# A change to a kernel

A Trainium2 kernel in raw Bass. Each change is traced through the code before it is run; then its result is given, and at the end why.

## The inputs

From the reference program:

~~~python
kernel_name = 'mk_seq_postln_d1_jaxref_r8_17b564'
~~~

The reference program's inputs, by name, type and shape:

~~~text
L0_attn_x: float32 [16, 512, 128]
L0_attn_Wz: float32 [128, 256]
L0_attn_Win: float32 [128, 648]
L0_attn_Wzg: float32 [256, 512]
L0_attn_Wout: float32 [512, 128]
L0_attn_dt_bias: float32 [8]
L0_attn_A_log: float32 [8]
L0_attn_D_param: float32 [8]
L0_ffn_P_w: float32 [64, 128]
L0_ffn_U1: float32 [12, 64]
L0_ffn_U2: float32 [12, 64]
L0_ffn_U3: float32 [12, 64]
L0_ffn_W1: float32 [12, 512, 128]
L0_ffn_W2: float32 [12, 128, 512]
L0_ffn_b2: float32 [12, 128]
~~~

## The kernel

This version passes the check below. Parts that the changes do not touch are left out, as marked.

~~~python
from contextlib import ExitStack
import numpy as np
import concourse.bass as bass
from concourse import mybir
F32 = mybir.dt.float32
F32R = mybir.dt.float32r
I32 = mybir.dt.int32
U32 = mybir.dt.uint32
ALU = mybir.AluOpType
ACT = mybir.ActivationFunctionType
AX = mybir.AxisListType
P = 128
D = 128
NB, T = 16, 512
NC = T // P
H, HD, NS = 8, 64, 64
NQ = H // 2
# ... lines 18 to 30 left out
MIX_USES = (
# ... lines 32 to 34 left out
    + [(f"zg{q}", "zg", q + 1) for q in range(NQ)]
    + [("X3", "Xd", 4), ("st01", "state", 2), ("st2", "state", 3)]
    + [(f"y{q}", "gated", q + 1) for q in range(NQ)]
# ... lines 38 to 66 left out
def layer_program(nc, x, Wz, Win, Wzg, Wout, dt_bias, A_log, D_param, P_w, U1T, U2T, U3T, W1T, W2T, b2, out):
    ctx = ExitStack()
    with ctx:
# ... lines 70 to 78 left out
        wout = sb("wout", [P, NQ, D])
# ... lines 80 to 86 left out
        x_in = sb("x_in", [P, NC, D])
# ... lines 88 to 95 left out
        S, St = sb("S", [P, NC - 1, NQ * HD]), sb("St", [P, NQ * HD])
# ... lines 97 to 100 left out
        zg = sb("zg", [P, NQ, T])
# ... lines 102 to 106 left out
        total = sb("total", [P, NC * NQ])
# ... lines 108 to 116 left out
        x1 = fbuf[:, 0, :].rearrange("p (c d) -> p c d", c=NC)
# ... lines 118 to 137 left out
        for name, n in dict(
            ps_xT=1, xT=1, xT_lo=1, ps_dtB=1, dt_raw=1, dt_v=15, dt_s=2, dt_q=1, a_split=1, ps_BC=1, BC=1,
            ps_z=NK, tanh=NK, silu=NK, silu_hi=NK, silu_lo=NK, ps_X=NC, Xd=NC, ps_zg=NQ, zg=NQ,
            ps_dA=1, dA=1, ecum=1, ps_G=1, Gm=1, ps_ends=1, ends=1, end_dt=1, Xde=NC - 1,
            ps_st=2, state=NC - 1, st_tmp=NC - 2, ctd=NQ, scan=H, G_dt=H, W=H,
            ps_yq=NQ, gated=NQ, ps_out=1, v=1,
            ln1_v=7, ln1_s=2, x1=1, ps_x1T=1, x1T=1, ps_lg=1, lg=1, rt_v=8, rt_s=1, dw=1, ps_dwT=1, dwT=1,
# ... lines 145 to 150 left out
        product("x_in", 1, 16)
# ... lines 152 to 154 left out
        for n in range(2):
            product(f"row_in{n}", E // 2, 16)
            product(f"seg_in{n}", H // 2, 16, 1)
            product(f"ctd_in{n}", NQ, 16)
        sems = {n: ctx.enter_context(nc.semaphore("set_" + n)) for n in
                ("win", "wz", "wzg", "wbdt", "small", "decay_par", "ring0", "ring1", "ring2", "ring3",
                 "late0", "late1", "late2", "late3", "late4", "late5", "diag", "seg0", "seg1", "seg2", "seg3", "b2_zero", "b2_in", "x_first", "wzg_hi", "w_hi", "w_hi_v", "w_lo0", "w_lo1",
                 "ident", "masks", "cast", "chain", "alog", "neg_a", "ps_r", "router", "pad", "zero")}
        waited = {}
        def wait(eng, name, b, k=None):
            p = prods[name]
            v = (b.off - p.start) * p.n * p.step + (p.n if k is None else k) * p.step
            seen = waited.setdefault(id(eng), {})
            if (b.reg is None and v <= 0) or seen.get(name, -10**9) >= v:
                return
            seen[name] = v
            eng.wait_ge(p.sem, v if b.reg is None else b.reg * (p.n * p.step) + v)
            if eng is SP:
                alone(SP)
# ... lines 174 to 216 left out
        PE, DVE, AC, PO, SP = nc.tensor, nc.vector, nc.scalar, nc.gpsimd, nc.sync
# ... lines 218 to 225 left out
        def setup(eng):
            if eng is SP:
                SP.dma_start(x_in[:, :, :], x[0].rearrange("(c p) d -> p c d", p=P)).then_inc(prods["x_in"].sem, 16)
# ... lines 229 to 231 left out
                SP.dma_start(neg_a[:, :], A_log.partition_broadcast(P)).then_inc(sems["decay_par"], 16)
                SP.dma_start(d_b[:, :], D_param.partition_broadcast(P)).then_inc(sems["decay_par"], 16)
                SP.dma_start(st_wzg, Wzg.rearrange("(k p) n -> p k n", p=P)).then_inc(sems["wzg"], 16)
                SP.wait_ge(sems["pad"], 5)
                SP.dma_start(dA_dram.rearrange("h (c t) -> (h c) t", t=P), cum_t[0:H * NC, :]).then_inc(sems["zero"], 16)
                SP.dma_start(pw, P_w[:, :]).then_inc(sems["small"], 16)
                for r, u in enumerate((U1T, U2T, U3T)):
                    SP.dma_start(ut[:, r * E:(r + 1) * E], u[:, :]).then_inc(sems["small"], 16)
                load_w(SP, range(RING))
                SP.dma_start(acc[:, :, :], x_rows(Batch(None, 1))).then_inc(sems["x_first"], 16)
                SP.dma_start(wout[:, :, :], Wout.rearrange("(q p) n -> p q n", p=P)).then_inc(sems["small"], 16)
            if eng is PO:
                PO.memset(ident4[:, :], 0.0).then_inc(sems["ident"], 1)
                PO.wait_ge(sems["ident"], 1)
                PO.affine_select(out=ident4[:, :], in_=ident4[:, :], compare_op=ALU.not_equal, fill=1.0, base=0,
                                 pattern=[[0, NC], [-1, P]], channel_multiplier=1).then_inc(sems["ident"], 1)
                PO.memset(wbdt[:, :], 0.0).then_inc(sems["pad"], 1)
                PO.memset(ut, 0.0).then_inc(sems["pad"], 1)
                PO.memset(rows[:, :], 0.0).then_inc(sems["pad"], 1)
                PO.memset(BT[:, :], 0.0).then_inc(sems["pad"], 1)
                PO.memset(cum_t[:, :], 0.0).then_inc(sems["pad"], 1)
                for m in (upper[:, :], strict):
                    PO.memset(m, 1.0).then_inc(sems["masks"], 1)
                PO.memset(dwpad[:, :, :], 0.0).then_inc(sems["masks"], 1)
                PO.iota(iota_i[:, :], pattern=[[1, E]], base=0, channel_multiplier=0).then_inc(sems["masks"], 1)
                PO.wait_ge(sems["masks"], 4)
                PO.affine_select(out=upper[:, :], in_=upper[:, :], compare_op=ALU.is_ge, fill=0.0, base=0,
                                 pattern=[[1, P]], channel_multiplier=-1).then_inc(sems["masks"], 1)
                PO.affine_select(out=strict, in_=strict, compare_op=ALU.is_gt, fill=0.0, base=0,
                                 pattern=[[-1, P]], channel_multiplier=1).then_inc(sems["masks"], 1)
            if eng is DVE:
                DVE.wait_ge(sems["win"], 16)
                DVE.wait_ge(sems["pad"], 1)
                round_rest(1, st_win[:, 0:2 * NS], wbc_hi[:, :], wbc_lo[:, :])
                DVE.tensor_copy(wbdt[:, 0:NS], st_win[:, 0:NS]).then_inc(sems["wbdt"], 1)
                DVE.tensor_copy(wbdt[:, NS:NS + H], st_win[:, 2 * NS:2 * NS + H]).then_inc(sems["wbdt"], 1)
            if eng is PE:
                PE.wait_ge(sems["ident"], 2)
            if eng is AC:
                AC.preload_act_table_set(LOG_EXP)
                AC.wait_ge(sems["pad"], 5)
        def setup_z(eng):
            if eng is DVE:
                DVE.wait_ge(sems["wz"], 16)
                round_rest(2, st_wz, wz_hi[:, :], wz_lo[:, :])
                round_rest(3, st_win[:, 2 * NS + H:], wx_hi[:, :], wx_lo[:, :])
            if eng is PE:
                PE.wait_ge(sems["cast"], 1)
                PE.wait_ge(sems["wbdt"], 2)
        def setup_masks(eng):
            if eng is DVE:
                DVE.wait_ge(sems["masks"], 6)
                DVE.wait_ge(sems["ident"], 2)
                DVE.tensor_copy(strict_r[:, :], strict).then_inc(sems["cast"], 1)
                DVE.tensor_copy(iota_e[:, :], iota_i[:, :]).then_inc(sems["cast"], 1)
                DVE.tensor_copy(unit[:, :], ident4[:, :]).then_inc(sems["cast"], 1)
                DVE.wait_ge(sems["decay_par"], 48)
        def setup_zg(eng):
            if eng is AC:
                AC.wait_ge(sems["wzg"], 16)
                AC.activation(wzg_hi[:, :, :], st_wzg, ACT.Copy, scale=0.5).then_inc(sems["wzg_hi"], 1)
            if eng is DVE:
                DVE.wait_ge(sems["wzg_hi"], 1)
                DVE.scalar_tensor_tensor(wzg_lo[:, :, :], st_wzg, 0.5, wzg_hi[:, :, :].bitcast(F32),
                                         ALU.mult, ALU.subtract).then_inc(sems["cast"], 1)
# ... lines 297 to 303 stand in the diff
        def w_tile(k):
            if k < E:
                return W1T[:, k, :], w1_hi[:, k, :], w1_lo[:, k, :]
            kc, g = divmod(k - E, NG)
            cols = slice(g * T, (g + 1) * T)
            return W2T[kc * P:(kc + 1) * P, cols], w2_hi[:, kc, cols], w2_lo[:, kc, cols]
        def w_stage(k):
            if k < N1:
                return fbuf[:, k % RING, :], sems[f"ring{k % RING}"], 16 * (k // RING + 1)
            slot = late_slot[k - N1]
            return late_stage[slot], sems[f"late{slot}"], 16 * late_slot[:k - N1 + 1].count(slot)
        def w_before(k):
            if k < N1:
                return k - RING
            same = [j for j in range(N1, k) if late_slot[j - N1] == late_slot[k - N1]]
            return same[-1] if same else -1
        def on_dve(k):
            return k in LO_V
        def rests(k):
            return sum(on_dve(j) == on_dve(k) for j in range(k + 1))
        def load_w(eng, ks):
            for k in ks:
                at, landed, n = w_stage(k)
                if eng is SP:
                    old = w_before(k)
                    if old >= 0:
                        if old >= NHP:
                            SP.wait_ge(sems["w_hi"], old - NHP + 1)
                        SP.wait_ge(sems["w_lo1" if on_dve(old) else "w_lo0"], rests(old))
                        SP.wait_ge(landed, n - 16)
                    SP.dma_start(at, w_tile(k)[0]).then_inc(landed, 16)
        def split_w(eng, ks):
            for k in ks:
                _, hi, lo = w_tile(k)
                at, landed, n = w_stage(k)
                if k < NHP:
                    if eng is DVE:
                        DVE.wait_ge(landed, n)
                        DVE.tensor_copy(hi, at).then_inc(sems["w_hi_v"], 1)
                        DVE.wait_ge(sems["w_hi_v"], k + 1)
                elif eng is AC:
                    AC.wait_ge(landed, n)
                    AC.copy(hi, at).then_inc(sems["w_hi"], 1)
                if eng is (DVE if on_dve(k) else PO):
                    if k >= NHP:
                        eng.wait_ge(sems["w_hi"], k - NHP + 1)
                    eng.tensor_tensor(lo, at, hi.bitcast(F32), ALU.subtract).then_inc(sems["w_lo1" if on_dve(k) else "w_lo0"], 1)
        def load_b2(eng):
            if eng is PO:
                wait(PO, "scan", Batch(None, 0))
                PO.memset(b2_sb[:, :, :], 0.0).then_inc(sems["b2_zero"], 1)
            if eng is SP:
                SP.wait_ge(sems["b2_zero"], 1)
                for c in range(NC):
                    SP.dma_start(b2_sb[B2ROW + c:B2ROW + E * NC:NC, c, :], b2[:, :]).then_inc(sems["b2_in"], 16)
        def first_weights_ready(eng):
            if eng in (PE, DVE, AC):
                eng.wait_ge(sems["w_lo0"], rests(N1 - 1))
                eng.wait_ge(sems["w_lo1"], len(LO_V))
                eng.wait_ge(sems["w_hi"], N1 - NHP)
        def second_weights_ready(eng):
            if eng is PE:
                PE.wait_ge(sems["b2_in"], 16 * NC)
            if eng in (PE, AC, DVE):
                eng.wait_ge(sems["w_lo0"], rests(NW - 1))
# ... lines 369 to 386 left out
        def mix_x(eng, b, early=False, parts=(0, 1)):
            if eng is PE:
                if early:
                    PE.wait_ge(sems["x_first"], 16)
                else:
                    wait(PE, "x_in", b)
                xs = acc if early else x_in
                ps = mix_bank(b, "xT")
                for c in range(NC):
                    last = PE.transpose(ps[:, tok(c)], xs[:, c, :], ident[:, :])
                sig("ps_xT", last)
            if eng is AC:
                wait(AC, "ps_xT", b)
                wait(AC, "ps_X" if early else "ps_yq", b.prev())
                if 0 in parts:
                    AC.copy(xT_hi[:, :], bank_of("xT", b)[:, :])
                if 1 in parts:
                    sig("xT", AC.copy(xT[:, :], bank_of("xT", b)[:, :]))
            if eng is DVE:
                wait(DVE, "xT", b)
                wait(DVE, "ps_X" if early else "ps_yq", b.prev())
                sig("xT_lo", DVE.tensor_tensor(xT_lo[:, :], xT[:, :], xT_hi[:, :].bitcast(F32), ALU.subtract))
        def mix_dt(eng, b):
            if eng is PE:
                wait(PE, "xT", b)
                ps = mix_bank(b, "dtB")
                for c in range(NC):
                    last = PE.matmul(ps[:, c * P:c * P + NS + H], xT[:, tok(c)], wbdt[:, :], start=True, stop=True)
                sig("ps_dtB", last)
            ps = bank_of("dtB", b)[:, :].rearrange("p (c n) -> p c n", c=NC)
            e, u, den, one, m, q = (dt_s[:, n, :] for n in range(6))
            flat = delta[:, :, :].rearrange("p c h -> p (c h)")
            if eng is AC:
                wait(AC, "ps_dtB", b)
                wait(AC, "ps_st", b.prev())
                AC.copy(B_tok[:, :, :], ps[:, :, 0:NS])
                wait(AC, "G_dt", b.prev())
                sig("dt_raw", AC.copy(delta[:, :, :], ps[:, :, NS:NS + H]))
        def mix_step(eng, b, on=PO, table=True, parts=(0, 1)):
            e, u, den, one, m, q = (dt_s[:, n, :] for n in range(6))
            flat = delta[:, :, :].rearrange("p c h -> p (c h)")
            if eng is AC:
                if table:
                    AC.preload_act_table_set(LOG_EXP)
                wait(AC, "dt_v", b, 4)
                sig("dt_s", AC.activation(e, e, ACT.Exp))
                wait(AC, "dt_v", b, 5)
                sig("dt_s", AC.activation(m, u, ACT.Ln))
            if eng is DVE and on is PO:
                wait(DVE, "dt_v", b, 8)
                sig("dt_q", DVE.reciprocal(q, den))
            if eng is on:
                n = [0 if 0 in parts else 4]
                def step(ins):
                    link(on, "dt_v", b, ins, n)
                    alone(on)
            if eng is on and 0 in parts:
                wait(on, "dt_raw", b)
                step(on.tensor_tensor(delta[:, :, :], delta[:, :, :], bias_b[:, :].unsqueeze(1).to_broadcast([P, NC, H]),
                                      ALU.add))
                step(on.tensor_scalar(e, flat, 0.0, None, ALU.min))
                step(on.tensor_scalar(flat, flat, 0.0, None, ALU.max))
                step(on.tensor_tensor(e, e, flat, ALU.subtract))
            if eng is on and 1 in parts:
                wait(on, "dt_s", b, 1)
                alone(on)
                step(on.tensor_scalar(u, e, 1.0, None, ALU.add))
                step(on.tensor_scalar(den, u, -1.0, None, ALU.add))
                step(on.tensor_scalar(one, den, 0.0, None, ALU.is_equal))
                step(on.tensor_tensor(den, den, one, ALU.add))
                if on is DVE:
                    sig("dt_q", DVE.reciprocal(q, den))
                wait(on, "dt_q", b)
                step(on.tensor_tensor(q, q, e, ALU.mult))
                wait(on, "dt_s", b, 2)
                step(on.tensor_tensor(q, q, m, ALU.mult))
                step(on.tensor_tensor(one, one, e, ALU.mult))
                step(on.tensor_tensor(q, q, one, ALU.add))
                step(on.tensor_tensor(flat, flat, q, ALU.add))
                wait(on, "ps_ends", b.prev())
                wait(on, "ps_dA", b.prev())
                step(on.tensor_tensor(a, delta[:, :, :], neg_a[:, :].unsqueeze(1).to_broadcast([P, NC, H]), ALU.mult))
                step(on.tensor_copy(a_hi[:, :, :], a))
                sig("a_split", on.tensor_tensor(a_lo[:, :, :], a, a_hi[:, :, :].bitcast(F32), ALU.subtract))
# ... lines 471 to 482 left out
        def mix_load_next(eng, b):
            if eng is SP:
                wait(SP, "ps_xT", b)
                wait(SP, "x1", b)
                sig("x_in", SP.dma_start(x_in[:, :, :], x_rows(Batch(b.reg, b.off + 1))))
# ... lines 488 to 508 left out
        def mix_silu_split(eng, b, on=PO):
# ... lines 510 to 518 left out
        def mix_X(eng, b, cs, on=DVE):
# ... lines 520 to 527 left out
        def mix_zg(eng, b, ns=range(NQ)):
            for q in ns:
                if eng is PE:
                    wait(PE, "silu_lo", b)
                    ps = mix_bank(b, f"zg{q}")
                    w = slice(q * P, (q + 1) * P)
                    sig("ps_zg", mm3(ps[:, :], [(wzg_hi[:, k, w], wzg_lo[:, k, w], sp_hi[:, k, :], sp_lo[:, k, :])
                                                for k in range(NK)]))
                if eng is AC:
                    wait(AC, "ps_zg", b, q + 1)
                    wait(AC, "ps_out", b.prev())
                    sig("zg", AC.copy(zg[:, q, :], bank_of(f"zg{q}", b)[:, :]))
        R1 = slice(0, H * NC)
        def mix_rates(eng, b, start=True):
# ... lines 542 to 592 left out
        def mix_ends(eng, b):
# ... lines 594 to 601 left out
            if eng is AC:
# ... lines 603 to 606 left out
                for j in range(2):
                    n = slice(j * NS, (j + 1) * NS)
                    sums = bank_of("rates", b)[n, P + 64:P + 64 + NC * H].rearrange("p (q j c) -> p j c q", q=NQ, j=2)
# ... lines 610 to 623 left out
        def mix_states(eng, b):
            N = NQ * HD
# ... lines 626 to 637 left out
            if eng is DVE:
                for c, (use, at, k) in enumerate(place):
# ... lines 640 to 644 left out
                    else:
                        wait(DVE, "state", b, c)
                        sig("st_tmp", DVE.tensor_tensor(
                            St[:, :].rearrange("p (q n) -> p q n", n=HD), S[:, c - 1, :].rearrange("p (q n) -> p q n", n=HD),
                            total[:, c * NQ:(c + 1) * NQ].unsqueeze(2).to_broadcast([P, NQ, HD]), ALU.mult))
# ... lines 650 to 670 left out
        def mix_decay(eng, b, h):
# ... lines 672 to 681 left out
                sig("scan", DVE.tensor_tensor_scan(W, first_seg[h % 4] if first(b) else seg_b[h % 2][:, :], unit[:, :], 0.0, ALU.mult, ALU.add))
            ahead = 4 if first(b) else 2
            if eng is SP and h + ahead < H:
                wait(SP, "scan", b, h + 1)
                seg_row(b, h + ahead)
            if eng is PO:
                wait(PO, "scan", b, h + 1)
                wait(PO, "G_dt" if first(b) else "G_skip", b, h + 1)
                sig("W", PO.tensor_tensor(W, W, Gh[h % 2][:, :, :].rearrange("p c t -> p (c t)"), ALU.mult))
        def mix_from_start(eng, b, q):
            if eng is DVE:
                wait(DVE, f"ctd_in{q % 2}", b, 2 * (q // 2 + 1))
                wait(DVE, "BC", b)
                sig("ctd", DVE.tensor_tensor(ctd[:, q % 2, :], ctd[:, q % 2, :], CT[:, P:T], ALU.mult))
        def skip_tables(eng):
            if eng is PO:
                PO.wait_ge(sems["decay_par"], 48)
                for n in range(2):
                    PO.tensor_tensor(row_b[n][:, :].rearrange("p (h t) -> p h t", h=NC),
                                     ident4[:, :].rearrange("p (h t) -> p h t", h=NC),
                                     d_b[:, n * NC:(n + 1) * NC].unsqueeze(2).to_broadcast([P, NC, P]),
                                     ALU.mult).then_inc(sems["diag"], 1)
        def mix_y_skip(eng, b, q):
            if eng is PE:
                ps = mix_bank(b, f"y{q}")
                PE.wait_ge(sems["diag"], 2)
                wait(PE, "Xd", b)
                for c in range(NC):
                    for j in range(2):
                        h = 2 * q + j
                        PE.matmul(ps[j * HD:(j + 1) * HD, tok(c)], Xd[:, c, h * HD:(h + 1) * HD],
                                  row_b[h // NC][:, tok(h % NC)], start=(c == 0), stop=False)
        def mix_y(eng, b, q):
            if eng is PE:
                ps = mix_bank(b, f"y{q}")
                wait(PE, "W", b, 2 * q + 2)
                for c in range(NC):
                    for j in range(2):
                        h = 2 * q + j
                        at = j * T + c * P
                        PE.matmul(ps[j * HD:(j + 1) * HD, tok(c)], Xd[:, c, h * HD:(h + 1) * HD],
                                  Wt[:, q % 2, at:at + P], start=(c == 0 and not first(b)), stop=False)
                wait(PE, "state", b)
                wait(PE, "ctd", b, q + 1)
                alone(PE)
                for c in range(1, NC):
                    for j in range(2):
                        n = slice(j * NS, (j + 1) * NS)
                        last = PE.matmul(ps[j * HD:(j + 1) * HD, tok(c)], S[n, c - 1, q * HD:(q + 1) * HD],
                                         ctd[n, q % 2, (c - 1) * P:c * P],
                                         start=False, stop=c == NC - 1)
                sig("ps_yq", last)
            if eng is SP and q + 2 < NQ:
                start_row(b, q + 2)
            if eng is DVE:
                wait(DVE, "ps_yq", b, q + 1)
                wait(DVE, "zg", b, q + 1)
                sig("gated", DVE.tensor_tensor(zg[:, q, :], bank_of(f"y{q}", b)[:, :], zg[:, q, :], ALU.mult))
        def mix_out(eng, b):
            if eng is PE:
                wait(PE, "gated", b)
                ps = mix_bank(b, "out")
                for c in range(NC):
                    for q in range(NQ):
                        last = PE.matmul(ps[:, tok(c)], zg[:, q, tok(c)], wout[:, q, :], start=(q == 0), stop=(q == NQ - 1))
                sig("ps_out", last)
            if eng is DVE:
                wait(DVE, "ps_out", b)
                sig("v", DVE.tensor_tensor(x_in[:, :, :], bank_of("out", b)[:, :].rearrange("p (c d) -> p c d", c=NC),
                                           x_in[:, :, :], ALU.add))
        def norm_stats(eng, b, pre, src):
            veps, lnv, r0 = (nrm[:, k, :] for k in range(3))
            if eng is DVE:
                n = [0]
                for c in range(NC):
                    last = DVE.bn_stats(st6[:, c, :], src[:, c, :])
                link(DVE, pre + "_v", b, last, n)
                alone(DVE)
                for c in range(NC):
                    last = DVE.bn_aggr(mv[:, c, :], st6[:, c, :])
                link(DVE, pre + "_v", b, last, n)
                sig(pre + "_v", DVE.tensor_scalar(veps, mv[:, :, 1], LN_EPS, None, ALU.add))
        def norm_root(eng, b, pre):
            veps, lnv, r0 = (nrm[:, k, :] for k in range(3))
            if eng is AC:
                wait(AC, pre + "_v", b, 3)
                sig(pre + "_s", AC.activation(lnv, veps, ACT.Ln))
                wait(AC, pre + "_s", b, 1)
                sig(pre + "_s", AC.activation(r0, lnv, ACT.Exp, scale=-0.5))
        def norm_apply(eng, b, pre, src, dst, done, before_write):
            veps, lnv, r0, t0, t1, rstd = (nrm[:, k, :] for k in range(6))
            if eng is DVE:
                n = [3]
                wait(DVE, pre + "_v", b, 3)
                wait(DVE, pre + "_s", b)
                link(DVE, pre + "_v", b, DVE.tensor_tensor(t0, r0, r0, ALU.mult), n)
                link(DVE, pre + "_v", b, DVE.tensor_tensor(t1, t0, veps, ALU.mult), n)
                link(DVE, pre + "_v", b, DVE.tensor_scalar(t0, t1, -0.5, 1.5, ALU.mult, ALU.add), n)
                link(DVE, pre + "_v", b, DVE.tensor_tensor(rstd, r0, t0, ALU.mult), n)
                before_write()
                for c in range(NC):
                    last = DVE.tensor_scalar(dst[:, c, :], src[:, c, :], mv[:, c, 0:1], rstd[:, c:c + 1],
                                             ALU.subtract, ALU.mult)
                sig(done, last)
                wait(DVE, done, b)
        def route_norm(eng, b):
            route_stats(eng, b)
            route_scale(eng, b)
        def route_stats(eng, b, table=True):
            if eng is DVE:
                wait(DVE, "v", b)
            norm_stats(eng, b, "ln1", x_in)
            if eng is AC and table:
                AC.preload_act_table_set(LOG_EXP)
            norm_root(eng, b, "ln1")
        def route_scale(eng, b):
            norm_apply(eng, b, "ln1", x_in, x1, "x1", lambda: wait(DVE, "acc", b.prev()))
        def route_transpose(eng, b):
            if eng is PE:
                wait(PE, "x1", b)
                wait(PE, "acc", b.prev())
                for c in range(NC):
                    last = PE.transpose(rb[:, tok(c)], x1[:, c, :], ident[:, :])
                sig("ps_x1T", last)
            if eng is AC:
                wait(AC, "ps_x1T", b)
                wait(AC, "ps_lg", b.prev())
                sig("x1T", AC.copy(x1T, rb[:, :]))
        def route_logits(eng, b, on=AC):
            if eng is PE:
                wait(PE, "x1T", b)
                ps = mix_bank(b, "lg")
                for c in range(NC):
                    last = PE.matmul(ps[:, c * P:c * P + NR * E], x1T[:, tok(c)], router[:, :], start=True, stop=True)
                sig("ps_lg", last)
            if eng is on:
# ... lines 818 to 897 left out
        def expert_split(eng, b, e, parts=(0, 1)):
# ... lines 899 to 954 left out
        def expert_b2(eng, b):
# ... lines 956 to 959 left out
            if eng is DVE:
# ... lines 961 to 963 left out
                sig("acc", DVE.tensor_tensor(acc[:, :, :], rb[:, :].rearrange("p (c d) -> p c d", c=NC), x1, ALU.add))
                wait(DVE, "acc", b)
        def expert_out(eng, b, c, gs=range(NG)):
# ... lines 967 to 976 left out
                    def gelu_ready(k):
                        if m == 0:
                            wait(PE, ("gelu_lo", "gelu_lo_v")[k % 2], b, k // 2 + 1)
                    sig("ps_y", mm3(hb[m % NH][:, :], [(sp_hi[:, k, tok(c)], sp_lo[:, k, tok(c)], w2_hi[:, k, w], w2_lo[:, k, w])
                                                       for k in range(NH)], before=gelu_ready))
                if eng is DVE:
                    wait(DVE, "ps_y", b, m + 1)
                    for s in range(EG):
                        e = g * EG + s
                        n = c * per + e
                        ps, w, dst = hb[m % NH][:, s * D:(s + 1) * D], dw2[:, c, e:e + 1], (acc[:, c, :], acc_odd[:, :])[e % 2]
                        if e >= 2:
                            wait(DVE, "comb", b, n - 1)
                        if e == 1:
                            sig("comb", DVE.tensor_scalar(dst, ps, w, None, ALU.mult))
                        else:
                            sig("comb", DVE.scalar_tensor_tensor(dst, ps, w, dst, ALU.mult, ALU.add))
            if eng is DVE and NG - 1 in gs:
                wait(DVE, "comb", b, (c + 1) * per - 1)
                sig("comb", DVE.tensor_tensor(acc[:, c, :], acc[:, c, :], acc_odd[:, :], ALU.add))
                wait(DVE, "comb", b, (c + 1) * per)
        def expert_norm_stats(eng, b):
            if eng is DVE:
                wait(DVE, "comb", b)
            norm_stats(eng, b, "ln2", acc)
        def expert_norm(eng, b):
            norm_apply(eng, b, "ln2", acc, acc, "o", lambda: None)
            store(eng, b)
        def store(eng, b):
            if eng is SP:
                wait(SP, "o", b)
                sig("stored", SP.dma_start(out_rows(b), acc[:, :, :]))
        def experts(eng, b, es, ahead):
            for e in es:
                while ahead[0] <= min(e + 2, E - 1):
                    expert_prep(eng, b, ahead[0])
                    ahead[0] += 1
                expert_in(eng, b, e)
        def body(eng, b, front_next, norm_before=True):
            p, nxt = b.prev(), Batch(b.reg, b.off + 1)
            ahead = [4]
            if norm_before:
                expert_split(eng, p, 0, [1])
                mix_scores(eng, b)
                mix_silu_split(eng, b)
                mix_rates(eng, b)
                mix_ends(eng, b)
            elif eng is PE:
                wait(PE, "dwT", p)
                wait(PE, "Xd", b, 2)
            if norm_before:
                expert_prep(eng, p, 1)
            expert_in(eng, p, 0)
            if norm_before:
                mix_X(eng, b, [2])
                expert_norm_stats(eng, p.prev())
                mix_zg(eng, b)
                mix_X(eng, b, [3])
                norm_root(eng, p.prev(), "ln2")
            expert_prep(eng, p, 2)
            expert_in(eng, p, 1)
            expert_prep(eng, p, 3)
            if norm_before:
                mix_states(eng, b)
            else:
                split_w(eng, range(N1 + 4, N1 + 6))
# ... lines 1043 to 1077 stand in the diff
                if q < NQ - 1:
                    mix_score_skip(eng, b, 2 * q + 2)
# ... lines 1080 to 1085 stand in the diff
                second_weights_ready(eng)
            expert_b2(eng, p)
            mix_out(eng, b)
            route_norm(eng, b)
            expert_out(eng, p, 0)
            if front_next:
                mix_load_next(eng, b)
            route_transpose(eng, b)
            expert_out(eng, p, 1)
            route_logits(eng, b)
            route_weights(eng, b)
            expert_out(eng, p, 2, range(0, 1))
            if front_next:
                mix_x(eng, nxt)
            expert_out(eng, p, 2, range(1, NG))
            route_rows(eng, b)
            if front_next:
                mix_bc(eng, nxt)
                mix_dt(eng, nxt)
            expert_out(eng, p, 3, range(0, 1))
            if front_next:
                mix_step(eng, nxt, table=False)
                mix_z(eng, nxt)
                if eng is AC:
                    AC.preload_act_table_set(LOG_EXP)
            expert_row(eng, b, 0)
            expert_split(eng, b, 0, [0])
            expert_out(eng, p, 3, range(1, NG - 1))
            if front_next:
                mix_X(eng, nxt, [0, 1])
            expert_out(eng, p, 3, range(NG - 1, NG))
        def keep_busy(bank, n):
            for _ in range(n):
                PE.matmul(bank[:, 0:P], ident[:, :], ident[:, :], start=True, stop=True)
        def start_pe(b, nxt):
            keep_busy(rb, 4)
            mix_x(PE, b)
            keep_busy(rb, 6)
            PE.wait_ge(sems["wbdt"], 2)
            mix_dt(PE, b)
            setup_z(PE)
            mix_bc(PE, b)
            PE.wait_ge(sems["cast"], 3)
            mix_z(PE, b)
            mix_X(PE, b, range(4))
            PE.wait_ge(sems["masks"], 6)
            PE.wait_ge(sems["cast"], 4)
            mix_rates(PE, b)
            mix_ends(PE, b)
            router_product(PE)
            keep_busy(rb, 6)
            mix_scores(PE, b)
            keep_busy(rb, 12)
            mix_states(PE, b)
            mix_x(PE, nxt, True)
            PE.wait_ge(sems["router"], 1)
            PE.wait_ge(sems["cast"], NCAST)
            mix_zg(PE, b, range(2))
            mix_y_skip(PE, b, 0)
            mix_y(PE, b, 0)
            mix_zg(PE, b, range(2, 4))
            mix_y_skip(PE, b, 1)
            mix_y(PE, b, 1)
            mix_dt(PE, nxt)
            mix_bc(PE, nxt)
            mix_y_skip(PE, b, 2)
            mix_y(PE, b, 2)
            mix_z(PE, nxt)
            mix_y_skip(PE, b, 3)
            mix_y(PE, b, 3)
            keep_busy(rb, 6)
            mix_out(PE, b)
            mix_X(PE, nxt, range(2))
            keep_busy(rb, 14)
            route_transpose(PE, b)
            route_logits(PE, b)
            mix_scores(PE, nxt)
            mix_rates(PE, nxt)
            mix_ends(PE, nxt)
            mix_X(PE, nxt, [2])
            mix_zg(PE, nxt, range(2))
            keep_busy(hb[3], 4)
            route_rows(PE, b)
            mix_zg(PE, nxt, range(2, 4))
            mix_X(PE, nxt, [3])
            keep_busy(hb[1], 6)
            mix_states(PE, nxt)
            keep_busy(hb[1], 10)
            first_weights_ready(PE)
        def start_dve(b, nxt):
            mix_x(DVE, b)
            setup_z(DVE)
            neg_a_ready(DVE)
            setup_masks(DVE)
            split_w(DVE, range(0, 2))
            mix_step(DVE, b)
            mix_z(DVE, b)
            mix_X(DVE, b, range(2))
            mix_silu_split(DVE, b, on=DVE)
            DVE.wait_ge(sems["zero"], 16)
            mix_rates(DVE, b)
            setup_zg(DVE)
            mix_X(DVE, b, range(2, 4))
            split_w(DVE, range(2, 4))
            router_product(DVE)
            mix_x(DVE, nxt, True)
            mix_decay(DVE, b, 0)
            mix_decay(DVE, b, 1)
            mix_states(DVE, b)
            mix_from_start(DVE, b, 0)
            for q in range(1, NQ):
                mix_decay(DVE, b, 2 * q)
                mix_decay(DVE, b, 2 * q + 1)
                mix_from_start(DVE, b, q)
                mix_y(DVE, b, q - 1)
            mix_y(DVE, b, NQ - 1)
            mix_step(DVE, nxt)
            mix_z(DVE, nxt)
            mix_out(DVE, b)
            route_stats(DVE, b)
            first_weights_ready(DVE)
            route_scale(DVE, b)
            route_logits(DVE, b, on=DVE)
            route_weights(DVE, b)
            mix_rates(DVE, nxt)
            expert_row(DVE, b, 0)
            expert_row(DVE, b, 1)
            mix_states(DVE, nxt)
        def start_act(b, nxt):
            mix_x(AC, b)
            neg_a_ready(AC)
            mix_dt(AC, b)
            setup_zg(AC)
            mix_step(AC, b, table=False)
            mix_z(AC, b)
            mix_silu_split(AC, b, on=DVE)
            AC.preload_act_table_set(LOG_EXP)
            mix_rates(AC, b)
            mix_ends(AC, b)
            mix_bc(AC, b)
            split_w(AC, range(2, 4))
            mix_scores(AC, b)
            mix_score_step(AC, b, 0)
            mix_score_step(AC, b, 1)
            split_w(AC, range(4, 6))
            mix_x(AC, nxt, True)
            mix_zg(AC, b, range(2))
            mix_score_step(AC, b, 2)
            mix_score_step(AC, b, 3)
            split_w(AC, [6])
            mix_zg(AC, b, [2])
            mix_score_step(AC, b, 4)
            mix_zg(AC, b, [3])
            mix_score_step(AC, b, 5)
            split_w(AC, [7])
            mix_score_step(AC, b, 6)
            split_w(AC, [8])
            mix_score_step(AC, b, 7)
            mix_dt(AC, nxt)
            mix_bc(AC, nxt)
            mix_step(AC, nxt, table=False)
            split_w(AC, range(9, 12))
            mix_z(AC, nxt)
            AC.preload_act_table_set(LOG_EXP)
            mix_silu_split(AC, nxt)
            mix_X(AC, nxt, [0], on=AC)
            route_stats(AC, b, table=False)
            mix_X(AC, nxt, [1], on=AC)
            first_weights_ready(AC)
            split_w(AC, range(N1, N1 + 2))
            route_transpose(AC, b)
            mix_scores(AC, nxt)
            mix_rates(AC, nxt)
            mix_ends(AC, nxt)
            mix_X(AC, nxt, [2], on=AC)
            route_weights(AC, b)
            mix_zg(AC, nxt, range(1))
            route_rows(AC, b)
            mix_zg(AC, nxt, range(1, 4))
            mix_X(AC, nxt, [3], on=AC)
            split_w(AC, range(N1 + 2, N1 + 4))
            expert_split(AC, b, 0)
            expert_split(AC, b, 1)
        def start_pool(b, nxt):
            neg_a_ready(PO)
            mix_step(PO, b)
            skip_tables(PO)
            mix_ends(PO, b)
            split_w(PO, range(4, 6))
            for q in range(NQ):
                mix_decay(PO, b, 2 * q)
                mix_decay(PO, b, 2 * q + 1)
                if 0 < q < NQ - 1:
                    split_w(PO, [5 + q])
            mix_step(PO, nxt)
            split_w(PO, range(8, 12))
            load_b2(PO)
            mix_silu_split(PO, nxt)
            wait(PO, "lg", b)
            split_w(PO, range(N1, N1 + 2))
            wait(PO, "dwr", b)
            mix_ends(PO, nxt)
            split_w(PO, range(N1 + 2, N1 + 4))
            expert_split(PO, b, 0)
            expert_split(PO, b, 1)
        def start_sp(b, nxt):
            load_w(SP, range(RING, RING + 2))
            SP.wait_ge(sems["zero"], 16)
            mix_rates(SP, b, start=False)
            seg_row(b, 3)
            start_rows(SP, b)
            wait(SP, "ps_xT", nxt)
            seg_row(b, 2)
            load_w(SP, range(6, 8))
            for h in range(2):
                mix_decay(SP, b, h)
            load_w(SP, [8])
            mix_decay(SP, b, 2)
            mix_y(SP, b, 0)
            load_w(SP, [9])
            mix_decay(SP, b, 3)
            mix_y(SP, b, 1)
            load_w(SP, range(10, 12))
            wait(SP, "scan", b)
            load_w(SP, range(N1, N1 + 3))
            wait(SP, "W", b)
            load_w(SP, range(N1 + 3, N1 + 5))
            load_b2(SP)
            wait(SP, "x1", b)
            load_w(SP, [N1 + 5])
            route_rows(SP, b)
            expert_row(SP, b, 0)
            expert_row(SP, b, 1)
            load_w(SP, [N1 + LATE])
            SP.wait_ge(sems["w_lo0"], rests(N1 + 2))
            mix_rates(SP, nxt, start=False)
            start_rows(SP, nxt)
        def mixture_alone(eng, b):
            ahead = [4]
            expert_split(eng, b, 0, [1])
            expert_prep(eng, b, 1)
            expert_in(eng, b, 0)
            expert_prep(eng, b, 2)
            expert_in(eng, b, 1)
            expert_prep(eng, b, 3)
            experts(eng, b, [2, 3], ahead)
            expert_norm_stats(eng, b.prev())
            if eng is AC:
                AC.preload_act_table_set(LOG_EXP)
            norm_root(eng, b.prev(), "ln2")
            experts(eng, b, [4, 5], ahead)
            expert_norm(eng, b.prev())
            experts(eng, b, range(6, E), ahead)
            expert_gelu(eng, b)
            expert_b2(eng, b)
            for c in range(NC):
                expert_out(eng, b, c)
            expert_norm_stats(eng, b)
            if eng is AC:
                AC.preload_act_table_set(LOG_EXP)
            norm_root(eng, b, "ln2")
            expert_norm(eng, b)
        def program(eng):
            waited[id(eng)] = {}
            setup(eng)
            first_two = Batch(None, 0), Batch(None, 1)
# ... lines 1352 to 1361 left out
            body(eng, Batch(None, 1), True, norm_before=False)
# ... lines 1363 to 1385 left out
        for p in prods.values():
            written = 3 if p.name != "x_in" else 2
# ... lines 1388 to 1408 left out
~~~

## The check

Each version is built for the chip and then run in the instruction-level simulator with its race detector on. The run must end, and the outputs must be finite and agree with the reference within bounds. A version can fail by a data race, a semaphore race, a deadlock, NaN or inf, wrong values, a read of memory that it has not written, or a refusal by the build. The simulator fills memory that was never written with NaN and refuses most reads of bytes that still belong to an earlier tile.

## Change 1, to the kernel above

~~~diff
--- before.py
+++ after.py
@@ -297,7 +297,7 @@
                 DVE.wait_ge(sems["cast"], NCAST)
         NW, RING, LATE = 2 * E, 4, 6
         N1, NHP, LO_V = 12, 2, (0, 1, 2, 3)
-        late_slot = (4, 2, 3, 0, 1, 5, 4, 4, 4, 4, 4, 4)
+        late_slot = (4, 2, 3, 0, 1, 5, 4, 5, 4, 5, 4, 5)
         late_stage = [Gh[0][:, :, :].rearrange("p c t -> p (c t)"),
                       Gh[1][:, :, :].rearrange("p c t -> p (c t)"), seg_b[0][:, :], seg_b[1][:, :],
                       acc[:, :, :].rearrange("p c d -> p (c d)"), x_in[:, :, :].rearrange("p c d -> p (c d)")]
@@ -1043,35 +1043,29 @@
                 if eng is AC:
                     AC.wait_ge(sems["w_lo0"], rests(N1 + 4))
             mix_score_step(eng, b, 0)
-            if eng is SP and not norm_before:
-                SP.wait_ge(sems["w_lo0"], rests(N1 + 5))
-                mix_load_next(eng, p)
             experts(eng, p, [2], ahead)
             mix_score_skip(eng, b, 0)
             mix_decay(eng, b, 0)
             mix_score_step(eng, b, 1)
             e = 3
-            k = N1 + LATE
+            late_split = ([18], [], [19], [20], [21], [22], [23], [])
+            late_load = ([], [19, 20], [], [21], [22], [23], [], [])
             for q in range(NQ):
                 mix_from_start(eng, b, q)
+                experts(eng, p, [e], ahead)
                 if not norm_before:
-                    split_w(eng, [k])
-                    k += 1
-                experts(eng, p, [e], ahead)
-                if not norm_before and k < NW:
-                    load_w(eng, [k])
+                    split_w(eng, late_split[2 * q])
+                    load_w(eng, late_load[2 * q])
                 mix_score_skip(eng, b, 2 * q + 1)
                 mix_decay(eng, b, 2 * q + 1)
                 if q < NQ - 1:
                     mix_score_step(eng, b, 2 * q + 2)
                 if q > 0:
                     mix_y(eng, b, q - 1)
-                if not norm_before and q > 1:
-                    split_w(eng, [k])
-                    k += 1
                 experts(eng, p, [e + 1], ahead)
-                if not norm_before and q > 1 and k < NW:
-                    load_w(eng, [k])
+                if not norm_before:
+                    split_w(eng, late_split[2 * q + 1])
+                    load_w(eng, late_load[2 * q + 1])
                 if q == NQ - 1 and norm_before:
                     expert_norm(eng, p.prev())
                 e += 2
@@ -1080,6 +1074,9 @@
                     mix_decay(eng, b, 2 * q + 2)
                     mix_score_step(eng, b, 2 * q + 3)
             experts(eng, p, range(e, E), ahead)
+            if eng is SP and not norm_before:
+                SP.wait_ge(sems["w_lo0"], rests(NW - 1))
+                mix_load_next(eng, p)
             mix_y(eng, b, NQ - 1)
             expert_gelu(eng, p)
             if not norm_before:
~~~

### Trace

1. The diff, hunk by hunk.
 - `late_slot` changes from slot 4 six times at the end to `4, 5, 4, 5, 4, 5`. Tiles 19, 21 and 23 now stage in `x_in` (slot 5, semaphore `late5`); 18, 20 and 22 stay in `acc` (slot 4, `late4`).
 - The SP block before `experts(eng, p, [2], ahead)` goes: the wait on `w_lo0` for `rests(N1 + 5)` and `mix_load_next(eng, p)`.
 - The counter `k` is replaced by tables `late_split` and `late_load`, indexed `2 * q` and `2 * q + 1`. The first split of each trip moves behind `experts(eng, p, [e], ahead)`.
 - The second split moves behind `experts(eng, p, [e + 1], ahead)`.
 - After the last experts, SP waits on `w_lo0` for `rests(NW - 1)` and then does `mix_load_next(eng, p)`.

2. Sizes. `late_slot` has 12 entries and N1 = 12, so NW = 24 and E = 12. With LO_V = (0,1,2,3), `rests(k)` = k - 3 for k from 4: rests(17) = 14, rests(18) = 15, rests(23) = 20. The new slots are 12:4, 13:2, 14:3, 15:0, 16:1, 17:5, 18:4, 19:5, 20:4, 21:5, 22:4, 23:5. Each slot holds 512 fp32 per partition, and `x_in` is [P, 4, 128], the same size.

3. Are all tiles loaded and split once, and in order? `start_sp` loads 12 to 16, then 17 and 18. The table loads 19, 20, 21, 22, 23. Splits are 12 to 15 in the start programs, 16 and 17 in the body's `else`, then 18, none, 19, 20, 21, 22, 23, none. Both AC and PO walk this list ascending, so `w_hi` reaching `k - 1` and `w_lo0` reaching `k - 3` still name tile k. Complete.

4. First trip, q = 0. AC and PO split 18 at index 0, needing `late4` at 16*2 = 32 (12, 18), which `start_sp` issued. At index 1 SP loads 19: `w_before(19)` = 17, so it waits `w_hi` >= 16, `w_lo0` >= 14, `late5` >= 16. Tile 17 is split before the loop. Then 20: old = 18, waits `w_hi` >= 17, `w_lo0` >= 15, `late4` >= 32. PO's split of 18 stands at index 0, ahead in its own queue. Does PO reach it without a later SP instruction? PO stands behind its `experts` of 3; the printed `experts` makes preps up to e + 2 on SP in the same call, which SP has passed before index 1. No backward edge shows there.

5. Middle trips. q = 1: split 19 at index 2 needs `late5` 32, loaded at index 1. Split 20 at index 3 needs `late4` 48, also loaded. SP loads 21 at index 3: old = 19, `w_lo0` >= 16, given by index 2. q = 2: split 21 at index 4 needs `late5` 48. SP loads 22 at index 4: old = 20, `w_lo0` >= 17, given by index 3. Split 22 at index 5 needs `late4` 64; SP loads 23 at index 5 with old = 21, `w_lo0` >= 18, given by index 4.

6. Last trip. q = 3: split 23 at index 6 needs `late5` 16*4 = 64, issued at index 5. Nothing remains at index 7. Each load of a slot waits `n - 16` of that slot's own semaphore, so two DMAs never share it in flight; the Trainium skill's DMA page warns of counts filled by a later DMA, and this wait closes that.

7. Can the staging reads race the overwrite? AC reads `at` in `AC.copy(hi, at)` and PO reads it in `tensor_tensor(lo, at, ...)`. SP waits both semaphores for the old tile before each DMA, so reads end first.

8. Is `x_in` free for 19, 21, 23? Batch 0's `x_in` is last read by `norm_apply`, before `sig("x1")`. `start_sp` has `wait(SP, "x1", b)` before load 17, and 19 follows on the same queue. Batch 1's front half took its input from `acc`, through `mix_x(PE, nxt, True)`. Batch 1's next user of `x_in` is `mix_out`, after the loop. The row load for batch 1 formerly stood ahead of these tiles and would have been overwritten; it is now behind them.

9. Does the moved load wait for the last staging use? `SP.wait_ge(sems["w_lo0"], rests(NW - 1))` is 20, met by PO's rest of tile 23. That rest waited `w_hi` >= 22, after AC's copy, which waited `late5` 64. So both reads and the staging DMA's write are over before the new write.

10. Can that wait hang? SP arrives with 23 already loaded, and with seg rows issued by `mix_decay` up to h = 7 and `start_row` up to q = 3 by `mix_y` of 0 and 1. Expert preps are issued up to 11. PO's way to split 23 passes only `mix_decay` up to h = 6 and experts up to 9, all supplied from earlier SP instructions. `mix_y(eng, b, NQ - 1)` on SP issues nothing, since q + 2 < NQ is false. No cycle.

11. Does the consumer see batch 1's rows? `mix_out` on DVE waits `ps_out` and reads and writes `x_in`; no printed line there waits `x_in` for batch 1, and the early `mix_x` waits only `x_first`. `second_weights_ready` orders DVE behind `w_lo0` 20, which precedes the DMA rather than following it. Lines 369 to 386 are left out right after this function's last printed line, so the deciding wait cannot be read. The changed version issues the DMA later, closer to the read, but a wait on its completion count would not depend on that distance. If such a wait stands at or after `second_weights_ready`, SP's `mix_load_next` is already ahead of it in the program and no cycle forms. The printed lines neither remove nor alter any DVE wait.

12. Does `acc` lose protection? It takes 18, 20 and 22. `expert_b2` writes it on DVE after `second_weights_ready`, at `w_lo0` 20, past tile 22's rest. Closed.

13. Could moving the splits expose Gh, `seg_b` or the weights? Slots 0 to 3 hold tiles 13 to 16 only, as before, and the AC wait for `rests(N1 + 4)` remains. The W2 tiles are first used by `expert_out`, behind PE's wait on 20. `b2_in` is untouched. PO's and AC's added list forms emit nothing for an empty list, and `load_w` emits only on SP.

14. Count of `x_in` increments: still one batch-1 load, then one for the next batch, so later waits keep their values. `mix_load_next(eng, b)` later waits `x1` of batch 1, hence follows `v` and the normalisation.

15. Weighing. The slot alternation, the two tables and the final wait agree tile by tile. The riskiest new access is the batch-1 row load into `x_in` behind tile 23, closed on the write side by the wait for `rests(NW - 1)`. What stays open is the unseen wait of DVE on that load; if it is absent, a data race would be the first failure. The forecast is a pass.

Verdict before the run: it passes the check (chance of passing: 82 in 100).

### Result

The version failed with a data race.

~~~text
RaceCondition: Single-core race (core 0)
READ(x_in) without proper synchronization with prior op WRITE(x_in) that updates x_in to 32, but this READ only waited on x_in >= 16. The prior op is SDMA packets on HWDGE queue of SP (qSPDynamicHW) engines 0,1,2,3,4,5,6,7,8,9,10,11,12,13,14,15 (#91 on engine 0).
Prior Instruction I-264 :  SP DMACopy wait:S[set_w_lo0]>=20 out=[dt.float32@x_in_set:[[512, 128], [128, 4], [1, 128]]] in=[dt.float32@in_x_set+65536:[[128, 128], [16384, 4], [1, 128]]] queue=qSPDynamicHW mode=Copy oob_is_err=True cce_op=AluOpType.bypass single_packet=False ant_dge_precooked=True  update:S[x_in]+=16
Current Instruction I-10332 : DVE TensorTensor wait:S[ps_out]>=2 out=[dt.float32@x_in_set:[[512, 128], [1, 512]]] in=[dt.float32@mix_bank0_set:[[512, 128], [1, 512]], dt.float32@x_in_set:[[512, 128], [1, 512]]] op=AluOpType.add  update:S[v]++1
~~~

## Trying a fix

The message sets batch 1's row load (I-264) against the `tensor_tensor` of `mix_out` on DVE (I-10332). That load takes `x_in` from 16 to 32; the read is ordered only behind 16, batch 0's load. `mix_out` itself waits `ps_out` >= 2, and `ps_out` does not depend on `x_in` for batch 1: its transpose read `acc`. The `w_lo0` >= 20 on the load opens its issue and tells nothing of its landing. Change 1 set this off by moving `mix_load_next(eng, p)` behind the last experts, likely past the later SP transfers whose completions had covered it. The repair must give DVE the count (1 - 0) * 16 + 16 = 32 before `mix_out`. Beside `second_weights_ready`, only the first body gets it; the loop keeps its own ordering.

~~~diff
--- before.py
+++ after.py
@@ -1082,4 +1082,6 @@
             if not norm_before:
                 second_weights_ready(eng)
+                if eng is DVE:
+                    wait(DVE, "x_in", b)
             expert_b2(eng, p)
             mix_out(eng, b)
~~~

At 32 both whole row loads have landed, so the DVE read and its write over `x_in` follow the transfer. The next row load waits for `x1` of batch 1, which follows this wait, so its increment is safe. SP issues the load after tile 23's rest, before any need of DVE's later work, so no cycle shows. The main risk is another ordering lost with the move and hidden by this first race. Chance of passing: 85 in 100.

The patched version passed the check.

The run confirms the missing order: with `wait(DVE, "x_in", b)` in the first body no other fault shows. It does not confirm which transfer covered the read before, and the patched version was not run on a chip. The patch cures the fault and keeps the whole change. Standing before `expert_b2`, the wait also holds DVE's `acc` sum there, which does not touch `x_in`, so that overlap with the row load is given up. In later batches `mix_x` on PE waits `x_in`, so no other place needs mending.

## Why change 1 failed

The DMA page decides the case: only the full completion count shows that data has landed, and a count that lets a DMA start says nothing of its end.

The passing kernel has the same bare read, but there the row load preceded the loads of tiles 19 to 23 on SP. The same page says that each engine's semaphore write lands after every earlier write of that engine. The count of 20 that `second_weights_ready` waits for is reached only after tile 23 has landed on all 16 engines, and the rows went out earlier on the same engines, so that count covered the rows too.

A chip would be exposed too: DVE could read tile 23's weights, or the rows could land over its result. How often is not run.

The trace in hindsight. Step 11 went wrong. It noted that "no printed line there waits `x_in` for batch 1" and that the 20 "precedes the DMA rather than following it", then let a possible wait among the omitted lines carry the verdict. It also reasoned that the change removed no DVE wait. It never asked what ordered the old read. The removed SP block stood before the loads of tiles 19 to 23, and `second_weights_ready` waits for the last of them to be split. This was visible in the diff, `load_w`, `split_w`, `body` and `mix_out`.

Step 8 named `mix_out` as the next user of `x_in` without checking its wait against the moved load. Step 15 called the write side closed and forecast a pass with the read side open. The patched version supplies the wait that step 11 left open. The tile counts of steps 2 to 6 and the 22 of step 9 recount correctly.

To carry over. When a DMA moves later past other DMAs on its queue, find each reader of its destination and check whether it is ordered behind that DMA's own count, by its own wait or through another engine's, or was covered only by a later transfer that now comes first.
